# Cross-attention, ternary feed-forward, context attention and six local-attention layers

A Trainium2 kernel in raw Bass, and a series of changes to it. Each change is traced through the code, then its result is given.

The token tiles live in SBUF as `x_sb`, and each stage adds its result to them before `store` writes them out. In `local_layers` the vector engine first normalises the sixteen tiles into `x_in`, a view of `raw`, starting from a Ln/Exp estimate of `rstd` made by the scalar engine, and the tensor engine transposes them into PSUM. Six layers then run over four batches of two halves each; the work on one half overlaps the projections of the next, in a `Fori` loop whose first and last halves stand outside it. Sync loads weights, Pool rotates and shifts, the tensor engine multiplies and transposes, and the scalar and vector engines empty PSUM. Nothing orders the engines but semaphore counts, with thresholds computed from the half index `h`, the step index `q` and the layer.

## The inputs

The reference program's inputs, by name, type and shape:

~~~text
x: float32 [4, 512, 128]
ctx_1024: float32 [4, 77, 128]
mask_BxS2_bf1: bool [4, 77]
L0_xattn_Wq: float32 [128, 1024]
L0_xattn_Wk: float32 [128, 1024]
L0_xattn_Wv: float32 [128, 1024]
L0_xattn_Wo: float32 [1024, 128]
L0_xattn_bo: float32 [128]
L0_ffn_W1: float32 [512, 128]
L0_ffn_b1: float32 [512]
L0_ffn_W2: float32 [128, 512]
L0_ffn_b2: float32 [128]
L1_ffn_Wqkv: float32 [6, 128, 3072]
L1_ffn_q_scale: float32 [6, 64]
L1_ffn_k_scale: float32 [6, 64]
L1_ffn_Wo: float32 [6, 1024, 128]
L1_ffn_ln_g: float32 [6, 128]
L1_ffn_ln_b: float32 [6, 128]
L1_ffn_W1: float32 [6, 128, 682]
L1_ffn_b1: float32 [6, 682]
L1_ffn_W2: float32 [6, 341, 128]
L1_ffn_b2: float32 [6, 128]
~~~

## The kernel

This version passes the check below. Parts that the changes do not touch are left out, as marked.

~~~python
from contextlib import ExitStack
import numpy as np
import concourse.bass as bass
from concourse import mybir
ALU = mybir.AluOpType
ACT = mybir.ActivationFunctionType
F32 = mybir.dt.float32
BF16 = mybir.dt.bfloat16
U8 = mybir.dt.uint8
X_AXIS = mybir.AxisListType.X
P = 128
B, S, D = 4, 512, 128
M = 77
NT = S // P
TILES = B * NT
HEADS, DH = 16, 64
INNER = HEADS * DH
PAIRS = HEADS // 2
EPS = 1e-5
BANK = 512
ROUND = 1.5 * 2.0 ** 23
ds = bass.ds
def rsqrt_steps(eng, chain, y, v, t):
    chain(eng.tensor_tensor(t, y, y, ALU.mult))
    chain(eng.tensor_tensor(t, t, v, ALU.mult))
    chain(eng.tensor_scalar(t, t, -0.5, 1.5, ALU.mult, ALU.add))
    chain(eng.tensor_tensor(y, y, t, ALU.mult))
def cross_attention(nc, x_sb, ident, a):
    HB = 4
    NQ = HEADS // HB
    with ExitStack() as ctx:
        def sb(name, shape, dt=F32):
            return ctx.enter_context(nc.sbuf_tensor(name, shape, dt))
        def sem(name):
            return ctx.enter_context(nc.semaphore(name))
        ps = ctx.enter_context(nc.psum_tensor("ps_ca", [P, 8, BANK], F32))
# ... lines 37 to 84 left out
        E_CTX, E_WQ, E_K, E_V, E_A = 0, 1, 3, 3 + PAIRS, 3 + 2 * PAIRS
        E_VW = E_A + HEADS
        E_END = E_VW + B * NQ
# ... lines 88 to 91 left out
        def _(sp):
            sp.dma_start(ident[:, :], a["ident"]).then_inc(got["id"], 16)
            sp.dma_start(ctx_sb[:, :, :], a["ctx"].rearrange("b m d -> m b d")).then_inc(got["ctx"], 16)
            sp.dma_start(wq[:, :], a["wq"]).then_inc(got["wq"], 16)
            sp.dma_start(wk[:, :], a["wk"]).then_inc(got["wk"], 16)
            sp.dma_start(wv[:, :], a["wv"]).then_inc(got["wv"], 16)
            sp.dma_start(wo[:, :, :], a["wo"].rearrange("(c p) n -> p c n", p=P)).then_inc(got["wo"], 16)
        @block.gpsimd
        def _(pool):
            pool.memset(ones[:, :], 1.0).then_inc(rows_set, 1)
            pool.dma_start(x_sb[:, :, :], a["x"].rearrange("b (i p) d -> p (b i) d", p=P)).then_inc(got["x"], 16)
            pool.dma_start(mask_u8[:, :], a["mask"].rearrange("(o b) m -> o (b m)", o=1)).then_inc(got["mask"], 16)
            pool.dma_start(bo[:, :], a["bo"].rearrange("(o d) -> o d", o=1)).then_inc(got["bo"], 16)
# ... lines 105 to 123 left out
            def chain(ins):
                steps[0] += 1
                ins.then_inc(ln_chain, 1)
                dve.wait_ge(ln_chain, steps[0])
# ... lines 128 to 170 left out
        def _(act):
            act.wait_ge(ln_var, 1)
            act.activation(rstd[:, :], var[:, :], ACT.Ln).then_inc(ln_root, 1)
            act.wait_ge(ln_root, 1)
            act.activation(rstd[:, :], rstd[:, :], ACT.Exp, scale=-0.5).then_inc(ln_root, 1)
            for e in range(1, E_END, 2):
                act.wait_ge(made, e + 1)
                take_out(act, e, lambda o, i, s: act.activation(o, i, ACT.Copy, scale=s)).then_inc(odd_out, 1)
            with act.Fori(0, TILES) as n:
                act.wait_ge(xnT_made, n + 1)
                act.wait_ge(scores, n)
                act.activation(xnT[:, :], ps[:, 7, 0:P], ACT.Copy).then_inc(xnT_ready, 1)
                act.wait_ge(shifted, n + 1)
                act.activation(pr[:, :, :], pr[:, :, :], ACT.Exp).then_inc(expd, 1)
                act.wait_ge(o_made, n)
                for q in range(NQ):
                    act.wait_ge(turned, 4 * n + q + 1)
                    act.activation(prT[:, HB * q:HB * q + HB, :],
                                   ps[0:M, 4 + q % 2, :].rearrange("p (h t) -> p h t", h=HB), ACT.Copy).then_inc(turned_out, 1)
# ... lines 190 to 264 left out
def ternary_ffn(nc, x_sb, ident, a):
    H = 4 * D
    HC = H // P
    with ExitStack() as ctx:
        def sb(name, shape, dt=F32):
            return ctx.enter_context(nc.sbuf_tensor(name, shape, dt))
        def sem(name):
            return ctx.enter_context(nc.semaphore(name))
        ps_w = ctx.enter_context(nc.psum_tensor("ps_w", [P, 2, 2 * BANK], BF16))
        ps_s = ctx.enter_context(nc.psum_tensor("ps_s", [P, BANK], F32))
        ps_x = ctx.enter_context(nc.psum_tensor("ps_x", [P, 2 * BANK], BF16))
        ps_h = ctx.enter_context(nc.psum_tensor("ps_h", [P, BANK], F32))
        ps_t = ctx.enter_context(nc.psum_tensor("ps_t", [P, 2 * BANK], BF16))
        ps_y = ctx.enter_context(nc.psum_tensor("ps_y", [P, BANK], F32))
# ... lines 279 to 313 left out
        STEPS = 11
        block = ctx.enter_context(nc.Block())
        @block.sync
        def _(sp):
            sp.dma_start(w1[:, :, :], a["f0w1"].rearrange("(c p) d -> p c d", p=P)).then_inc(got_w, 16)
            sp.dma_start(w2[:, :], a["f0w2"]).then_inc(got_w, 16)
            sp.dma_start(b1[:, :], a["f0b1"].rearrange("(o n) -> o n", o=1).broadcast_to([P, H])).then_inc(got_b, 16)
            sp.dma_start(b2[:, :], a["f0b2"].rearrange("(o n) -> o n", o=1).broadcast_to([P, D])).then_inc(got_b, 16)
# ... lines 322 to 324 left out
            def chain(ins):
                steps[0] += 1
                ins.then_inc(chain_done, 1)
                dve.wait_ge(chain_done, steps[0])
# ... lines 329 to 386 left out
        def _(act):
            act.wait_ge(ln_var, 1)
            act.activation(rstd[:, :], var[:, :], ACT.Ln).then_inc(ln_root, 1)
            act.wait_ge(ln_root, 1)
            act.activation(rstd[:, :], rstd[:, :], ACT.Exp, scale=-0.5).then_inc(ln_root, 1)
            with act.Fori(0, TILES) as n:
                act.wait_ge(xqT_made, n + 1)
                act.activation(xqT[:, :], ps_x[:, 0:P], ACT.Copy).then_inc(xqT_ready, 1)
                act.wait_ge(h_biased, n + 1)
                act.activation(h[:, :], h[:, :], ACT.Gelu).then_inc(h_ready, 1)
                act.wait_ge(hqT_made, n + 1)
                act.activation(hqT[:, :, :], ps_t[:, 0:H].rearrange("p (c t) -> p c t", c=HC), ACT.Copy).then_inc(hqT_ready, 1)
        @block.tensor
        def _(pe):
            pe.wait_ge(wabs, 1)
            pe.matmul(ps_s[:, 0:2], ones[:, :], wsum[:, :], start=True, stop=True).then_inc(wsums, 1)
            for k, q in enumerate((w1q, w2q)):
                pe.wait_ge(wquant, k + 1)
                for c in range(HC):
                    last = pe.transpose(ps_w[:, k, c * P:(c + 1) * P], q[:, c * P:(c + 1) * P], ident_bf[:, :])
                last.then_inc(wturned, 1)
            pe.wait_ge(wready, 2)
            with pe.Fori(0, TILES) as n:
                pe.wait_ge(xq_ready, n + 1)
                pe.transpose(ps_x[:, 0:P], xq[:, :], ident_bf[:, :]).then_inc(xqT_made, 1)
                pe.wait_ge(xqT_ready, n + 1)
                pe.matmul(ps_h[:, :], xqT[:, :], w1T[:, :], start=True, stop=True).then_inc(h_made, 1)
                pe.wait_ge(hq_ready, n + 1)
                for c in range(HC):
                    last = pe.transpose(ps_t[:, c * P:(c + 1) * P], hq[:, c * P:(c + 1) * P], ident_bf[:, :])
                last.then_inc(hqT_made, 1)
                pe.wait_ge(hqT_ready, n + 1)
                for c in range(HC):
                    last = pe.matmul(ps_y[:, 0:D], hqT[:, c, :], w2T[:, c, :], start=(c == 0), stop=(c == HC - 1))
                last.then_inc(y_made, 1)
def context_attention(nc, x_sb, ident, a):
    with ExitStack() as ctx:
        def sb(name, shape, dt=F32):
            return ctx.enter_context(nc.sbuf_tensor(name, shape, dt))
        def sem(name):
            return ctx.enter_context(nc.semaphore(name))
        ps = ctx.enter_context(nc.psum_tensor("ps_xa", [P, 8, BANK], F32))
        PS_X, PS_S, PS_T, PS_O, PS_C = range(5)
# ... lines 430 to 451 left out
        def _(sp):
            sp.dma_start(ctx_sb[:, :, :], a["ctx"].rearrange("b m d -> m b d")).then_inc(got_ctx, 16)
        @block.vector
        def _(dve):
            steps = [0]
            def chain(ins):
                steps[0] += 1
                ins.then_inc(chain_done, 1)
                dve.wait_ge(chain_done, steps[0])
            for n in range(TILES):
                last = dve.bn_stats(stats[:, n, :], x_sb[:, n, :])
            chain(last)
            for n in range(TILES):
                last = dve.bn_aggr(mv[:, n, :], stats[:, n, :])
            chain(last)
            dve.tensor_scalar(var[:, :], mv[:, :, 1], EPS, None, ALU.add).then_inc(ln_var, 1)
            dve.wait_ge(ctx_turned, 1)
            dve.tensor_scalar(ctxT[:, :, :], ps[:, PS_C, 0:B * M].rearrange("p (b m) -> p b m", b=B), D ** -0.5, None,
                              ALU.mult).then_inc(ctxT_ready, 1)
            dve.wait_ge(ln_root, 2)
            dve.wait_ge(ln_var, 1)
            rsqrt_steps(dve, chain, rstd[:, :], var[:, :], tmp[:, :])
            with dve.Fori(0, TILES) as n:
                xt = x_sb[:, ds(n, 1), :].rearrange("p o d -> p (o d)")
                dve.wait_ge(xnT_made, n)
                dve.tensor_scalar(xn[:, :], xt, mv[:, ds(n, 1), 0], rstd[:, ds(n, 1)], ALU.subtract, ALU.mult).then_inc(xn_ready, 1)
                dve.wait_ge(scores, n + 1)
                dve.tensor_reduce(neg_mx[:, :], ps[:, PS_S, 0:M], X_AXIS, ALU.max, negate=True).then_inc(mx_ready, 1)
                dve.wait_ge(expd, n + 1)
                dve.reciprocal(rden[:, :], den[:, :]).then_inc(den_ready, 1)
                dve.wait_ge(o_made, n + 1)
                dve.wait_ge(den_ready, n + 1)
                dve.scalar_tensor_tensor(out=xt, in0=ps[:, PS_O, 0:D], scalar=rden[:, :], in1=xt,
                                         op0=ALU.mult, op1=ALU.add).then_inc(x_done, 1)
            dve.wait_ge(x_done, TILES)
        @block.scalar
        def _(act):
            act.wait_ge(ln_var, 1)
            act.activation(rstd[:, :], var[:, :], ACT.Ln).then_inc(ln_root, 1)
            act.wait_ge(ln_root, 1)
            act.activation(rstd[:, :], rstd[:, :], ACT.Exp, scale=-0.5).then_inc(ln_root, 1)
            with act.Fori(0, TILES) as n:
                act.wait_ge(xnT_made, n + 1)
                act.activation(xnT[:, :], ps[:, PS_X, 0:P], ACT.Copy).then_inc(xnT_ready, 1)
                act.wait_ge(mx_ready, n + 1)
                act.wait_ge(turned, n)
                act.activation(pr[:, :], ps[:, PS_S, 0:M], ACT.Exp, bias=neg_mx[:, :], accum_out=den[:, :]).then_inc(expd, 1)
                act.wait_ge(turned, n + 1)
                act.activation(prT[:, :], ps[0:M, PS_T, 0:P], ACT.Copy).then_inc(prT_ready, 1)
        @block.tensor
        def _(pe):
            pe.wait_ge(got_ctx, 16)
            for b in range(B):
                last = pe.transpose(ps[:, PS_C, b * M:(b + 1) * M], ctx_sb[:, b, :], ident[0:M, 0:M])
            last.then_inc(ctx_turned, 1)
            pe.wait_ge(ctxT_ready, 1)
            with pe.Fori(0, B) as b:
                with pe.Fori(0, NT) as i:
                    n = b * NT + i
                    pe.wait_ge(xn_ready, n + 1)
                    pe.transpose(ps[:, PS_X, 0:P], xn[:, :], ident[:, :]).then_inc(xnT_made, 1)
                    pe.wait_ge(xnT_ready, n + 1)
                    pe.wait_ge(expd, n)
                    pe.matmul(ps[:, PS_S, 0:M], xnT[:, :], ctxT[:, ds(b, 1), :].rearrange("p b m -> p (b m)"),
                              start=True, stop=True).then_inc(scores, 1)
                    pe.wait_ge(expd, n + 1)
                    pe.transpose(ps[0:M, PS_T, 0:P], pr[:, :], ident[:, :]).then_inc(turned, 1)
                    pe.wait_ge(prT_ready, n + 1)
                    pe.wait_ge(x_done, n)
                    pe.matmul(ps[:, PS_O, 0:D], prT[:, :], ctx_sb[:, ds(b, 1), :].rearrange("m b d -> m (b d)"),
                              start=True, stop=True).then_inc(o_made, 1)
L = 6
WIN = 32
HALF = S // 2
FF = 341
FF_ROWS = (128, 128, FF - 256)
QKV = 3 * INNER
WINDOWS = ((1, 2, 5, 6), (0, 3, 4, 7))
QUAD = 4
STEPS = HEADS // QUAD
NORM_SCALE = 2.0 ** 20
def local_layers(nc, x_sb, ident, a):
    with ExitStack() as ctx:
        def sb(name, shape, dt=F32):
            return ctx.enter_context(nc.sbuf_tensor(name, shape, dt))
        def sem(name):
            return ctx.enter_context(nc.semaphore("l_" + name))
        ps = ctx.enter_context(nc.psum_tensor("ps_l", [P, 8, BANK], F32))
        PB_S, PB_T, PB_O, PB_P, PB_Q = 0, 2, 3, 5, 7
# ... lines 541 to 568 left out
        mx = sb("mx_l", [P, 2, 2 * QUAD])
        den = sb("den_l", [P, 2, 2 * QUAD])
        pr = sb("pr_l", [P, 2, 2 * QUAD, 64])
        prT = sb("prT_l", [P, QUAD, P])
        o = sb("o_l", [P, 2, QUAD, DH])
        oT = sb("oT", [P, PAIRS, HALF])
        stats = sb("stats_l", [P, TILES, 6])
        mv = sb("mv_l", [P, TILES, 2])
        var = sb("var_l", [P, TILES])
        rstd = sb("rstd_l", [P, TILES])
        tmp = sb("tmp_l", [P, TILES])
        x_in = raw[:, 0, :].rearrange("p (n d) -> p n d", n=TILES)
        xc = sb("xc", [P, HALF])
        xc2 = sb("xc2", [P, HALF])
        vr = sb("vr", [P, HALF])
        rs = sb("rs", [P, HALF])
        gate = sb("gate", [P, 3, HALF])
        hid = sb("hid", [P, 3, HALF])
        got_c, got_ffn = sem("got_constants"), sem("got_ffn")
        got_qkv = [sem("got_qkv_even"), sem("got_qkv_odd")]
        set_done, x_turned, x_new = sem("set_done"), sem("x_turned"), sem("x_new")
        xs_ready, tab_ready, proj_made, sq_ready, proj_out = (
            sem(n) for n in ("xs_ready", "tab_ready", "proj_made", "sq_ready", "proj_out"))
        n2_done, n2_ready, n_root, rn_step, scaled = (sem(n) for n in ("n2_done", "n2_ready", "n_root", "rn_step", "scaled"))
        rot_step, rotated, qk_turned, qk_out, k_before, v_moved = (
            sem(n) for n in ("rot_step", "rotated", "qk_turned", "qk_out", "k_before", "v_moved_first"))
        v_moved = [v_moved, sem("v_moved_second")]
        scores, mx_done, shifted, expd, summed, rden_done = (
            sem(n) for n in ("scores", "mx_done", "shifted", "expd", "summed", "rden_done"))
        p_turned, p_out, pv_made, o_out, o_turned, oT_out = (
            sem(n) for n in ("p_turned", "p_out", "pv_made", "o_out", "o_turned", "oT_out"))
        attn_made, mid_ready, mean_made, centred, squared, var_made, var_ready, ln_root, ln_step, ln_ready = (
            sem(n) for n in ("attn_made", "mid_ready", "mean_made", "centred", "squared", "var_made", "var_ready",
                             "ln_root", "ln_step", "ln_ready"))
        hid_made, gated, hid_ready, y_made = (sem(n) for n in ("hid_made", "gated", "hid_ready", "y_made"))
        gate_begins, weigh_begins, move_begins = sem("gate_begins"), sem("weigh_begins"), sem("move_begins")
        in_chain, in_var, in_root, in_ready = (sem(n) for n in ("in_chain", "in_var", "in_root", "in_ready"))
        f_turned, f_done = sem("f_turned"), sem("f_done")
        N_CONST = 7 + 2 * 3
        N_FFN = 8 + 1 + 2
        HALVES = 2 * B * L
        block = ctx.enter_context(nc.Block())
        def layer(n):
            return n // B
        def later(eng, s, value):
            if not isinstance(value, int) or value > 0:
                eng.wait_ge(s, value)
        @block.sync
        def _(sp):
            def constant(dst, src):
                sp.dma_start(dst, src).then_inc(got_c, 16)
            constant(tabs[:, :, :, :], a["tabs"])
            constant(wm[:, :, :], a["wmask"])
            for k, name in enumerate(("qs", "ks")):
                constant(gains[:, :, k, :], a[name].rearrange("(o l) d -> o l d", o=1).broadcast_to([P, L, DH]))
            with nc.allow_non_contiguous_dma(reason="a few small vectors, once"):
                constant(lng[:, :], a["lng"].rearrange("l d -> d l"))
                constant(lnb[:, :], a["lnb"].rearrange("l d -> d l"))
                constant(b2[:, :], a["b2"].rearrange("l d -> d l"))
                for g in range(2):
                    for c, r in enumerate(FF_ROWS):
                        f0 = g * FF + c * P
                        constant(b1[0:r, :, 3 * g + c], a["b1"][:, f0:f0 + r].rearrange("l f -> f l"))
            with sp.Fori(0, L // 2) as l2:
                for odd in range(2):
                    l = 2 * l2 + odd
                    sp.dma_start(wqkv[:, odd, :], a["wqkv"][ds(l, 1)].rearrange("l p n -> p (l n)")).then_inc(got_qkv[odd], 16)
                    sp.wait_ge(x_new, 2 * 8 * (l + 1))
                    for hh in range(2):
                        for g in range(2):
                            src = a["lwo"][ds(l, 1)].rearrange("l (g j hh par d) n -> g hh par d (l j) n", g=2, j=2, hh=2, par=2)
                            for par in range(2):
                                c = 4 * g + 2 * par
                                sp.dma_start(wo[DH * hh:DH * hh + DH, c:c + 2, :], src[g, hh, par]).then_inc(got_ffn, 16)
                    sp.dma_start(w1[:, :], a["w1"][ds(l, 1)].rearrange("l p n -> p (l n)")).then_inc(got_ffn, 16)
                    sp.dma_start(w2[:, 0:2, :], a["w2"][ds(l, 1), 0:2 * P, :].rearrange("l (c p) n -> p (l c) n", p=P)).then_inc(got_ffn, 16)
                    sp.dma_start(w2[0:FF_ROWS[2], 2, :], a["w2"][ds(l, 1), 2 * P:FF, :].rearrange("l p n -> p (l n)")).then_inc(got_ffn, 16)
        V_MOVES = (4, 5)
        def moved(n, u):
            return 16 * V_MOVES[u] * (n + 1)
        def shift_values(eng, n, u, t):
            h = 2 * n + u
            later(eng, pv_made, STEPS * (h - 1))
            eng.wait_ge(proj_out, 12 * h + 6 * t + 6)
            eng.sem_inc(move_begins, 1)
            moves = [((0, 96, 128, v[0:32, u, 0]), (1, 0, 96, v[32:128, u, 0])),
                     ((0, 0, 64, v[32:96, u, 1]), (1, 96, 128, v[0:32, u, 1]))][t]
            if u == 1 and t == 0:
                moves += ((0, 64, 96, v[96:128, 0, 1]),)
            for slot, p0, p1, src in moves:
                eng.dma_start(vs[p0:p1, u, slot, :], src).then_inc(v_moved[u], 16)
        @block.gpsimd
        def _(pool):
            pool.wait_ge(got_c, 16 * N_CONST)
            def tables(n, u):
                h = 2 * n + u
                later(pool, rotated, 2 * (h - 1))
# ... lines 666 to 671 left out
            def rotate(n, u, t):
                h = 2 * n + u
                T = 2 * h + t
# ... lines 675 to 677 left out
                for k in range(2):
                    r = raw[:, t, k * INNER:(k + 1) * INNER].rearrange("p (h d) -> p h d", d=DH)
                    w = rot[:, t, k * INNER:(k + 1) * INNER].rearrange("p (h d) -> p h d", d=DH)
                    pool.tensor_tensor(w, r, tab[:, u, 2 * k, t:t + 1, :].broadcast_to([P, HEADS, DH]), ALU.mult).then_inc(rot_step, 1)
                    pool.wait_ge(rot_step, 4 * T + 2 * k + 1)
                    pool.tensor_tensor(r, r, tab[:, u, 2 * k + 1, t:t + 1, :].broadcast_to([P, HEADS, DH]), ALU.mult).then_inc(rot_step, 1)
                    pool.wait_ge(rot_step, 4 * T + 2 * k + 2)
                r = raw[:, t, :].rearrange("p (h c d) -> p h c d", c=2, d=DH // 2)
                w = rot[:, t, :].rearrange("p (h c d) -> p h c d", c=2, d=DH // 2)
                pool.tensor_tensor(w[:, :, 0, :], w[:, :, 0, :], r[:, :, 1, :], ALU.add)
                pool.tensor_tensor(w[:, :, 1, :], w[:, :, 1, :], r[:, :, 0, :], ALU.add).then_inc(rotated, 1)
            def half(n, u):
                tables(n, u)
                shift_values(pool, n, u, 0)
                rotate(n, u, 0)
                shift_values(pool, n, u, 1)
                rotate(n, u, 1)
            half(0, 0)
            with pool.Fori(0, B * L - 1) as n:
                half(n, 1)
                half(n + 1, 0)
            half(B * L - 1, 1)
        @block.vector
        def _(dve):
            setup, steps = [0], [0]
            def chain(ins):
                steps[0] += 1
                ins.then_inc(in_chain, 1)
                dve.wait_ge(in_chain, steps[0])
            for n in range(TILES):
                last = dve.bn_stats(stats[:, n, :], x_sb[:, n, :])
            chain(last)
            for n in range(TILES):
                last = dve.bn_aggr(mv[:, n, :], stats[:, n, :])
            chain(last)
            dve.tensor_scalar(var[:, :], mv[:, :, 1], EPS, None, ALU.add).then_inc(in_var, 1)
            dve.wait_ge(in_root, 2)
            dve.wait_ge(in_var, 1)
            rsqrt_steps(dve, chain, rstd[:, :], var[:, :], tmp[:, :])
            for n in range(TILES):
                dve.tensor_scalar(x_in[:, n, :], x_sb[:, n, :], mv[:, n, 0:1], rstd[:, n:n + 1], ALU.subtract, ALU.mult).then_inc(in_ready, 1)
            def set_up(ins):
                setup[0] += 1
                ins.then_inc(set_done, 1)
            set_up(dve.memset(mean_w[:, :], 1.0 / D))
            set_up(dve.tensor_copy(ident_bf[:, :], ident[:, :]))
            set_up(dve.memset(kT[:, 0, :, 0:WIN], 0.0))
# ... lines 725 to 727 left out
            set_up(dve.memset(xmid[DH:P, 0:1], 0.0))
            dve.memset(mx[:, :, :], 0.0).then_inc(shifted, 1)
            dve.wait_ge(got_c, 16 * N_CONST)
            for k in range(2):
                for j in range(2 * QUAD):
                    set_up(dve.tensor_copy(wmask[:, k, j, :], wm[:, 1 if k == 0 and j >= QUAD else 0, :]))
            dve.wait_ge(set_done, setup[0])
            for n in range(B):
                for u in range(2):
# ... lines 737 to 746 left out
            def norms(n, u, t, j):
                T = 2 * (2 * n + u) + t
                dve.wait_ge(sq_ready, 4 * T + j + 1)
                dve.tensor_reduce(n2[:, t, 8 * j:8 * j + 8], sq[:, j % 2, :].rearrange("p (h d) -> p h d", d=DH),
                                  X_AXIS, ALU.add).then_inc(n2_done, 1)
            def norms_ready(n, u, t):
                T = 2 * (2 * n + u) + t
                dve.wait_ge(n2_done, 4 * T + 4)
                dve.tensor_scalar(n2[:, t, :], n2[:, t, :], 1e-24, NORM_SCALE, ALU.max, ALU.mult).then_inc(n2_ready, 1)
            def scale(n, u, t):
                T = 2 * (2 * n + u) + t
# ... lines 758 to 762 left out
                dve.wait_ge(rn_step, 4 * T + 2)
                dve.tensor_scalar(z, z, -0.5 * NORM_SCALE ** 0.5, 1.5 * NORM_SCALE ** 0.5, ALU.mult, ALU.add).then_inc(rn_step, 1)
                dve.wait_ge(rn_step, 4 * T + 3)
                dve.tensor_tensor(y, y, z, ALU.mult).then_inc(rn_step, 1)
# ... lines 767 to 770 left out
            def shift(n, u, s):
# ... lines 772 to 780 left out
                dve.tensor_tensor(pr[:, s % 2, :, :], sc, mx[:, s % 2, :].unsqueeze(2).broadcast_to([P, 2 * QUAD, 64]),
                                  ALU.subtract).then_inc(shifted, 1)
            def sums(n, u, s):
                q = STEPS * (2 * n + u) + s
                dve.wait_ge(expd, q + 1)
                dve.tensor_reduce(den[:, s % 2, :], pr[:, s % 2, :, :], X_AXIS, ALU.add).then_inc(summed, 1)
                dve.wait_ge(summed, q + 1)
                dve.reciprocal(den[:, s % 2, :], den[:, s % 2, :]).then_inc(rden_done, 1)
            def take_o(n, u, s):
# ... lines 790 to 793 left out
                dve.tensor_tensor(o[:, :, :, :], ps[:, PB_O:PB_O + 2, 0:QUAD * DH].rearrange("p w (h d) -> p w h d", d=DH),
                                  den[:, s % 2, :].rearrange("p (w h) -> p w h", w=2).unsqueeze(3).broadcast_to([P, 2, QUAD, DH]),
                                  ALU.mult).then_inc(o_out, 1)
            def tail(n, u, more):
                h = 2 * n + u
# ... lines 799 to 801 left out
                dve.wait_ge(attn_made, h + 1)
                dve.tensor_tensor(xmid[0:DH, lo], ps[0:DH, PB_S, 0:HALF], slot[0:DH, lo], ALU.add).then_inc(mid_ready, 1)
                dve.tensor_tensor(xmid[DH:P, hi], ps[DH:P, PB_S, 0:HALF], slot[DH:P, hi], ALU.add).then_inc(mid_ready, 1)
                dve.wait_ge(mean_made, h + 1)
                dve.wait_ge(mid_ready, 2 * h + 2)
                dve.tensor_tensor(xc[:, :], xmid[:, lo], ps[:, PB_S + 1, 0:HALF], ALU.subtract).then_inc(centred, 1)
                dve.wait_ge(var_made, h + 1)
                dve.tensor_scalar(vr[:, :], ps[:, PB_S + 1, HALF:2 * HALF], EPS, None, ALU.add).then_inc(var_ready, 1)
                k = [0]
                def step(ins):
                    k[0] += 1
                    ins.then_inc(ln_step, 1)
                    dve.wait_ge(ln_step, 5 * h + k[0])
                dve.wait_ge(ln_root, 2 * h + 2)
# ... lines 816 to 819 left out
                dve.tensor_scalar(xc[:, :], xc[:, :], lng[:, ds(layer(n), 1)], lnb[:, ds(layer(n), 1)],
                                  ALU.mult, ALU.add).then_inc(ln_ready, 1)
                for c, r in enumerate(FF_ROWS):
                    dve.wait_ge(gated, 3 * h + c + 1)
                    bank = (PB_S, PB_S + 1, PB_O)[c]
                    dve.scalar_tensor_tensor(out=hid[0:r, c, :], in0=ps[0:r, bank, 0:HALF],
                                             scalar=b1[0:r, ds(layer(n), 1), c], in1=gate[0:r, c, :],
                                             op0=ALU.add, op1=ALU.mult).then_inc(hid_ready, 1)
                dve.wait_ge(y_made, h + 1)
                if more:
                    dve.wait_ge(xs_ready, h + 2)
                for p, cols in ((slice(0, DH), lo), (slice(DH, P), hi)):
                    dve.scalar_tensor_tensor(out=slot[p, cols], in0=ps[p, PB_O + 1, 0:HALF], scalar=b2[p, ds(layer(n), 1)],
                                             in1=xmid[p, cols], op0=ALU.add, op1=ALU.add).then_inc(x_new, 1)
            def half(bn, bu, an, au):
                A, B_ = an is not None, bn is not None
                if A:
                    take_x(an, au)
                if B_:
                    shift(bn, bu, 0)
                if A:
                    for j in range(4):
                        norms(an, au, 0, j)
                    norms_ready(an, au, 0)
                if B_:
                    sums(bn, bu, 0)
                    shift(bn, bu, 1)
                if A:
                    scale(an, au, 0)
                if B_:
                    sums(bn, bu, 1)
                    take_o(bn, bu, 0)
                    shift(bn, bu, 2)
                if A:
                    norms(an, au, 1, 0)
                    norms(an, au, 1, 1)
                if B_:
                    sums(bn, bu, 2)
                    take_o(bn, bu, 1)
                    shift(bn, bu, 3)
                if A:
                    norms(an, au, 1, 2)
                    norms(an, au, 1, 3)
                    norms_ready(an, au, 1)
                if B_:
                    sums(bn, bu, 3)
                    take_o(bn, bu, 2)
                if A:
                    scale(an, au, 1)
                if B_:
                    take_o(bn, bu, 3)
                    tail(bn, bu, A)
# ... lines 872 to 877 left out
            for n in range(TILES):
                dve.wait_ge(f_turned, n + 1)
                k = 2 * (n % 4)
                xt = x_sb[:, n, :].rearrange("p (w d) -> p w d", w=2)
                dve.tensor_tensor(xt, xt, ps[:, k:k + 2, 0:DH], ALU.add).then_inc(f_done, 1)
            dve.wait_ge(f_done, TILES)
        @block.scalar
        def _(act):
            act.wait_ge(in_var, 1)
            act.activation(rstd[:, :], var[:, :], ACT.Ln).then_inc(in_root, 1)
            act.wait_ge(in_root, 1)
            act.activation(rstd[:, :], rstd[:, :], ACT.Exp, scale=-0.5).then_inc(in_root, 1)
            act.wait_ge(set_done, 5 + B + 4 * QUAD)
            def take_proj(n, u, t, j):
                h = 2 * n + u
                T = 2 * h + t
                k = 6 * T + j
                bank = ps[:, PB_P + j % 2, :]
                act.wait_ge(proj_made, k + 1)
                if j < 4:
                    later(act, n2_done, 4 * T + j - 1)
                    act.activation(sq[:, j % 2, :], bank, ACT.Square).then_inc(sq_ready, 1)
                    later(act, rotated, T - 1)
                    act.activation(raw[:, t, j * BANK:(j + 1) * BANK], bank, ACT.Copy).then_inc(proj_out, 1)
                else:
                    later(act, pv_made, STEPS * (h - 1))
                    later(act, v_moved[u], moved(n - 1, u))
                    if u == 0:
                        later(act, v_moved[1], moved(n - 1, 1))
                    act.activation(v[:, u, t, (j - 4) * BANK:(j - 3) * BANK], bank, ACT.Copy).then_inc(proj_out, 1)
            def norm_roots(n, u, t):
                T = 2 * (2 * n + u) + t
                act.wait_ge(n2_ready, T + 1)
                later(act, scaled, T - 1)
                act.activation(rn[:, t, :], n2[:, t, :], ACT.Ln).then_inc(n_root, 1)
                act.wait_ge(n_root, 2 * T + 1)
                act.activation(rn[:, t, :], rn[:, t, :], ACT.Exp, scale=-0.5).then_inc(n_root, 1)
            def take_qk(n, u, t):
                h = 2 * n + u
                T = 2 * h + t
                later(act, scores, STEPS * (h - 1))
                if u == 1 and t == 0:
                    act.wait_ge(qk_out, 4 * T)
                    act.activation(kT[:, 1, :, 0:WIN], kT[:, 0, :, HALF:HALF + WIN], ACT.Copy).then_inc(k_before, 1)
                for g in range(4):
                    act.wait_ge(qk_turned, 4 * T + g + 1)
                    src = ps[:, PB_Q, :].rearrange("p (c t) -> p c t", c=4)
                    pairs = slice(4 * (g % 2), 4 * (g % 2) + 4)
                    dst = qT[:, u, pairs, t * P:(t + 1) * P] if g < 2 else kT[:, u, pairs, WIN + t * P:WIN + (t + 1) * P]
                    act.activation(dst, src, ACT.Copy).then_inc(qk_out, 1)
            def exps(n, u, s):
                q = STEPS * (2 * n + u) + s
                act.wait_ge(shifted, q + 2)
                act.activation(pr[:, s % 2, :, :], pr[:, s % 2, :, :], ACT.Exp).then_inc(expd, 1)
            def take_p(n, u, s):
                q = STEPS * (2 * n + u) + s
                act.wait_ge(p_turned, q + 1)
                act.wait_ge(pv_made, q)
                act.activation(prT[:, :, :], ps[:, PB_T, :].rearrange("p (h t) -> p h t", h=QUAD), ACT.Copy).then_inc(p_out, 1)
            def take_oT(n, u, s):
                h = 2 * n + u
# ... lines 939 to 944 left out
                for c in range(2):
                    y = src[:, 1, c].rearrange("p (a e t) -> p a e t", a=2, e=2)
                    last = act.activation(dst[:, c].rearrange("p a (e t) -> p a e t", e=4)[:, :, 0:4:3, :], y, ACT.Copy)
                last.then_inc(oT_out, 1)
            def tail_ln(n, u):
                h = 2 * n + u
                act.wait_ge(centred, h + 1)
                act.activation(xc2[:, :], xc[:, :], ACT.Square).then_inc(squared, 1)
                act.wait_ge(var_ready, h + 1)
                act.activation(rs[:, :], vr[:, :], ACT.Ln).then_inc(ln_root, 1)
                act.wait_ge(ln_root, 2 * h + 1)
                act.activation(rs[:, :], rs[:, :], ACT.Exp, scale=-0.5).then_inc(ln_root, 1)
            def tail_gate(n, u):
                h = 2 * n + u
                for c, r in enumerate(FF_ROWS):
                    act.wait_ge(hid_made, 3 * h + c + 1)
                    act.sem_inc(gate_begins, 1)
                    bank = (PB_S, PB_S + 1, PB_O)[c]
                    act.activation(gate[0:r, c, :], ps[0:r, bank, HALF:2 * HALF], ACT.Gelu,
                                   bias=b1[0:r, ds(layer(n), 1), 3 + c]).then_inc(gated, 1)
            def half(bn, bu, an, au):
                A, B_ = an is not None, bn is not None
                if A:
# ... lines 968 to 1011 left out
                half(n, 1, n + 1, 0)
            half(B * L - 1, 0, B * L - 1, 1)
            half(B * L - 1, 1, None, None)
        @block.tensor
        def _(pe):
            for h in range(2 * B):
                pe.wait_ge(in_ready, 2 * h + 2)
                for t in range(2):
                    last = pe.transpose(ps[:, h, t * P:(t + 1) * P], x_in[:, 2 * h + t, :], ident[:, :])
                last.then_inc(x_turned, 1)
            pe.wait_ge(set_done, 5 + B + 4 * QUAD)
            pe.wait_ge(x_new, 4 * B)
            def project(n, u, t, j):
                h = 2 * n + u
                k = 12 * h + 6 * t + j
                if t == 0 and j == 0:
                    pe.wait_ge(xs_ready, h + 1)
                    pe.wait_ge(got_qkv[0], 16 * (layer(n) // 2) + 16)
                    later(pe, got_qkv[1], 16 * ((layer(n) + 1) // 2))
                later(pe, proj_out, k - 1)
                w = wqkv[:, layer(n) % 2, j * BANK:(j + 1) * BANK] if isinstance(n, int) else \
                    wqkv[:, ds(layer(n) % 2, 1), j * BANK:(j + 1) * BANK].rearrange("p o n -> p (o n)")
                pe.matmul(ps[:, PB_P + j % 2, :], xs[:, u, t * P:(t + 1) * P], w, start=True, stop=True).then_inc(proj_made, 1)
            def turn_qk(n, u, t):
                T = 2 * (2 * n + u) + t
                pe.wait_ge(rotated, T + 1)
                for g in range(4):
                    later(pe, qk_out, 4 * T + g)
                    for c in range(4):
                        last = pe.transpose(ps[:, PB_Q, c * P:(c + 1) * P], rot[:, t, (4 * g + c) * P:(4 * g + c + 1) * P], ident[:, :])
                    last.then_inc(qk_turned, 1)
            def score(n, u, s):
                h = 2 * n + u
                q = STEPS * h + s
                g2, par = s // 2, s % 2
                if s == 0:
                    pe.wait_ge(qk_out, 8 * h + 8)
                    if u == 1:
                        pe.wait_ge(k_before, n + 1)
                    pe.wait_ge(x_new, 4 * B + 2 * h)
                pe.wait_ge(shifted, q)
                bank = ps[:, PB_S + s % 2, :]
                pe.matmul(bank, ident_bf[:, :], wmask[:, u, :, :].rearrange("p w j -> p (w j)"), start=True, stop=False,
                          skip_group_check=True)
                rows = slice(DH * par, DH * par + DH)
                for xy in range(2):
                    for j in range(QUAD):
# ... lines 1059 to 1062 left out
                                             kT[rows, u, 4 * g2 + j, WIN * w:WIN * w + 64],
                                             start=False, stop=True, skip_group_check=True)
                last.then_inc(scores, 1)
            def turn_p(n, u, s):
                q = STEPS * (2 * n + u) + s
                pe.wait_ge(expd, q + 1)
                pe.wait_ge(p_out, q)
                pe.wait_ge(oT_out, q if s == 0 else q - 1)
                p2 = pr[:, s % 2, :, :].rearrange("p w j -> p (w j)")
                for j in range(QUAD):
                    out = ps[:, PB_T, j * P:(j + 1) * P]
                    y1 = (QUAD + j + 1) * 64
                    pe.transpose(out, p2[:, y1 - P:y1], ident[:, :])
                    last = pe.transpose(out[0:64, :], p2[:, j * 64:(j + 1) * 64], ident[:, :])
                last.then_inc(p_turned, 1)
            def weigh(n, u, s):
                h = 2 * n + u
                q = STEPS * h + s
                g2, par = s // 2, s % 2
                if s == 0:
                    pe.wait_ge(proj_out, 12 * h + 12)
                    pe.wait_ge(v_moved[u], moved(n, u))
                pe.wait_ge(p_out, q + 1)
                pe.wait_ge(o_out, q)
                pe.sem_inc(weigh_begins, 1)
                places = ((v[:, u, 0], vs[:, u, 1], v[:, u, 1], vs[:, u, 0]),
                          (vs[:, u, 0], v[:, u, 0], vs[:, u, 1], v[:, u, 1]))
                for xy in range(2):
                    rows = slice(DH * xy, DH * xy + DH)
                    for j in range(QUAD):
                        head = 8 * g2 + 2 * j + par
# ... lines 1094 to 1099 left out
            def turn_o(n, u, s):
                q = STEPS * (2 * n + u) + s
                pe.wait_ge(o_out, q + 1)
                pe.wait_ge(p_out, q + 2 if s < STEPS - 1 else q + 1)
                later(pe, oT_out, q)
                for xy in range(2):
# ... lines 1106 to 1109 left out
            def tail_ln(n, u):
                h = 2 * n + u
                pe.wait_ge(oT_out, STEPS * h + STEPS)
                pe.wait_ge(got_ffn, 16 * N_FFN * layer(n) + 16 * N_FFN)
                pe.wait_ge(shifted, STEPS * h + STEPS + 1)
                for c in range(PAIRS):
                    last = pe.matmul(ps[:, PB_S, 0:HALF], wo[:, c, :], oT[:, c, :], start=(c == 0), stop=(c == PAIRS - 1))
# ... lines 1117 to 1121 left out
            def tail_ffn(n, u):
                h = 2 * n + u
                pe.wait_ge(ln_ready, h + 1)
                pe.wait_ge(o_out, STEPS * h + STEPS)
                for c, r in enumerate(FF_ROWS):
                    bank = (PB_S, PB_S + 1, PB_O)[c]
# ... lines 1128 to 1135 left out
            def half(bn, bu, an, au):
                A, B_ = an is not None, bn is not None
# ... lines 1138 to 1170 left out
                    tail_ln(bn, bu)
                if A:
                    turn_qk(an, au, 1)
                if B_:
                    tail_ffn(bn, bu)
            half(None, None, 0, 0)
            with pe.Fori(0, B * L - 1) as n:
                half(n, 0, n, 1)
                half(n, 1, n + 1, 0)
            half(B * L - 1, 0, B * L - 1, 1)
            half(B * L - 1, 1, None, None)
            pe.wait_ge(x_new, 4 * B + 2 * HALVES)
            for n in range(TILES):
# ... lines 1184 to 1187 left out
                pe.transpose(ps[:, k, 0:DH], xT[0:DH, b, t * P:(t + 1) * P], ident[0:DH, 0:DH])
                pe.transpose(ps[:, k + 1, 0:DH], xT[DH:P, b, t * P + 1:(t + 1) * P + 1], ident[DH:P, DH:P]).then_inc(f_turned, 1)
def store(nc, x_sb, out):
    with nc.semaphore("stored") as stored, nc.Block() as block:
        @block.sync
        def _(sp):
            sp.dma_start(out.rearrange("b (i p) d -> p (b i) d", p=P), x_sb[:, :, :]).then_inc(stored, 16)
            sp.wait_ge(stored, 16)
def program(nc, a, out, stages=4):
    with nc.sbuf_tensor("x_sb", [P, TILES, D], F32) as x_sb, nc.sbuf_tensor("ident", [P, P], F32) as ident:
# ... lines 1198 to 1205 left out
NAMES = {
# ... lines 1207 to 1232 left out
def kernel(**inputs):
# ... lines 1234 to 1238 left out
    args = {k[3:]: nc.dram_tensor(k, v.shape, mybir.dt.from_np(v.dtype), kind="ExternalInput").ap()
            for k, v in arrays.items()}
    out = nc.dram_tensor("out", (B, S, D), F32, kind="ExternalOutput").ap()
# ... lines 1242 to 1244 left out
~~~

## The check

Each version is built for the chip and then run in the instruction-level simulator with its race detector on. The run must end, and the outputs must be finite and agree with the reference within bounds. A version can fail by a data race (a PSUM bank conflict among them), a semaphore race, a deadlock, NaN or inf, wrong values, a read of memory that it has not written, or a refusal by the build. The simulator fills memory that was never written with NaN and refuses most reads of bytes that still belong to an earlier tile.

## Change 1, to the kernel above

This one passes the check and is taken as given; a later change starts from it.

~~~diff
--- before.py
+++ after.py
@@ -958,7 +958,6 @@
                 h = 2 * n + u
                 for c, r in enumerate(FF_ROWS):
                     act.wait_ge(hid_made, 3 * h + c + 1)
-                    act.sem_inc(gate_begins, 1)
                     bank = (PB_S, PB_S + 1, PB_O)[c]
                     act.activation(gate[0:r, c, :], ps[0:r, bank, HALF:2 * HALF], ACT.Gelu,
                                    bias=b1[0:r, ds(layer(n), 1), 3 + c]).then_inc(gated, 1)
~~~

## Change 2, to the kernel above

~~~diff
--- before.py
+++ after.py
@@ -1066,8 +1066,8 @@
             def turn_p(n, u, s):
                 q = STEPS * (2 * n + u) + s
                 pe.wait_ge(expd, q + 1)
-                pe.wait_ge(p_out, q)
-                pe.wait_ge(oT_out, q if s == 0 else q - 1)
+                later(pe, p_out, q)
+                later(pe, oT_out, q if s == 0 else q - 1)
                 p2 = pr[:, s % 2, :, :].rearrange("p w j -> p (w j)")
                 for j in range(QUAD):
                     out = ps[:, PB_T, j * P:(j + 1) * P]
@@ -1083,7 +1083,7 @@
                     pe.wait_ge(proj_out, 12 * h + 12)
                     pe.wait_ge(v_moved[u], moved(n, u))
                 pe.wait_ge(p_out, q + 1)
-                pe.wait_ge(o_out, q)
+                later(pe, o_out, q)
                 pe.sem_inc(weigh_begins, 1)
                 places = ((v[:, u, 0], vs[:, u, 1], v[:, u, 1], vs[:, u, 0]),
                           (vs[:, u, 0], v[:, u, 0], vs[:, u, 1], v[:, u, 1]))
@@ -1174,7 +1174,9 @@
                 if B_:
                     tail_ffn(bn, bu)
             half(None, None, 0, 0)
-            with pe.Fori(0, B * L - 1) as n:
+            half(0, 0, 0, 1)
+            half(0, 1, 1, 0)
+            with pe.Fori(1, B * L - 1) as n:
                 half(n, 0, n, 1)
                 half(n, 1, n + 1, 0)
             half(B * L - 1, 0, B * L - 1, 1)
~~~

The change turns three tensor-engine waits in `turn_p` and `weigh` into `later` calls and takes the first iteration out of the tensor engine's `Fori` loop as two plain `half` calls. Two things are to be checked: whether `later` omits only waits whose threshold is zero, and whether the unrolled calls and `pe.Fori(1, B * L - 1)` issue every half once, in order, with the same semaphore counts.

`later` calls `eng.wait_ge` when `value` is not a Python integer or is above zero, so it drops a wait only for an integer of 0 or less. In `turn_p` and `weigh`, `q = STEPS * (2 * n + u) + s`. With `n = 0, u = 0` the dropped waits are `p_out` and `o_out` at `q = 0`, and `oT_out` at `s = 0` (threshold 0) and `s = 1` (threshold `q - 1 = 0`). No threshold is negative, and a count of 0 holds from the start. Inside the loop `n` is not an integer and every wait stays; at `n = 23`, `q` is at least 184.

`half(0, 0, 0, 1)` and `half(0, 1, 1, 0)` are the loop body at `n = 0`. `pe.Fori(1, B * L - 1)` runs 1 to 22, and the two closing calls take 23, so the calls number 1 + 2 + 44 + 2 = 49, as with 23 trips. For an integer, `project` indexes `wqkv[:, layer(n) % 2, ...]`, slot 0 for `n` of 0 and 1, the slot that `ds` selects. The `then_inc` calls are unconditional, so every other engine sees the same counts.

Verdict: it passes the check.

Result: the version passed the check.

## Change 3, to the kernel above

~~~diff
--- before.py
+++ after.py
@@ -1027,7 +1027,7 @@
                 if t == 0 and j == 0:
                     pe.wait_ge(xs_ready, h + 1)
                     pe.wait_ge(got_qkv[0], 16 * (layer(n) // 2) + 16)
-                    later(pe, got_qkv[1], 16 * ((layer(n) + 1) // 2))
+                    pe.wait_ge(got_qkv[1], 16 * ((layer(n) + 1) // 2) + 1)
                 later(pe, proj_out, k - 1)
                 w = wqkv[:, layer(n) % 2, j * BANK:(j + 1) * BANK] if isinstance(n, int) else \
                     wqkv[:, ds(layer(n) % 2, 1), j * BANK:(j + 1) * BANK].rearrange("p o n -> p (o n)")
@@ -1049,7 +1049,7 @@
                     if u == 1:
                         pe.wait_ge(k_before, n + 1)
                     pe.wait_ge(x_new, 4 * B + 2 * h)
-                pe.wait_ge(shifted, q)
+                later(pe, shifted, q)
                 bank = ps[:, PB_S + s % 2, :]
                 pe.matmul(bank, ident_bf[:, :], wmask[:, u, :, :].rearrange("p w j -> p (w j)"), start=True, stop=False,
                           skip_group_check=True)
~~~

The change makes the wait on `got_qkv[1]` in `project` unconditional with a threshold one higher, and turns the wait on `shifted` in `score` into a `later` call. Two things are to be checked: whether the sync engine can issue the loads that bring `got_qkv[1]` to each threshold without needing `x_new` counts that follow from that `project`, and whether `later` omits only a zero threshold on `shifted`.

`project(0, 0, 0, 0)` is in layer 0, so its new threshold on `got_qkv[1]` is 16 * 0 + 1 = 1. That count comes from sync's `wqkv[:, odd, :]` load for `l = 1`, issued once `x_new` reaches 2 * 8 * 1 = 16, a count that this `project` itself follows through `pe.wait_ge(x_new, 4 * B)`. The load therefore goes out, with `.then_inc(got_qkv[odd], 16)`. The Trainium skill's page "DMA: Bandwidth & Descriptors" says that only the full 16 means all data landed; the count climbs in parts. A wait for 1 can pass part-way through that load: a semaphore race. The bytes are not harmed here, since layer 0 reads slot 0 of `wqkv`, but the check refuses the wait.

A second fault lies later. In layer 1 the threshold is 17, which needs the `l = 3` load; sync issues it after `x_new` reaches 48, when layer 1 is finished. That circle would also hang a chip, but layer 0's wait is met first.

In `score`, `later` can drop only an integer threshold of 0, which holds anyway. The race on `got_qkv[1]` remains.

Verdict: it fails with a semaphore race.

Result: the version failed with a semaphore race.

~~~text
SemaphoreRace: PE (I-3358) waits for semaphore $169 l_got_qkv_odd >= 1, which can be met part-way through SP (I-1286) (incremented it to 16): on hardware the wait may pass before all of it has landed.
~~~

## Change 4, on top of change 1

~~~diff
--- before.py
+++ after.py
@@ -1014,9 +1014,8 @@
         @block.tensor
         def _(pe):
             for h in range(2 * B):
-                pe.wait_ge(in_ready, 2 * h + 2)
                 for t in range(2):
-                    last = pe.transpose(ps[:, h, t * P:(t + 1) * P], x_in[:, 2 * h + t, :], ident[:, :])
+                    last = pe.transpose(ps[:, h, t * P:(t + 1) * P], x_sb[:, 2 * h + t, :], ident[:, :])
                 last.then_inc(x_turned, 1)
             pe.wait_ge(set_done, 5 + B + 4 * QUAD)
             pe.wait_ge(x_new, 4 * B)
~~~

The change makes the tensor engine's opening transposes read `x_sb` instead of `x_in` and removes their wait on `in_ready`, while the vector engine still computes `x_in`. Two things are to be checked: whether the vector engine's writes of `x_in` into `raw` are ordered before `take_proj` writes `raw`, and whether the layers compute the reference's values from `x_sb` as their input.

`x_in` is `raw[:, 0, :]`, 2048 columns for sixteen tiles. Its sixteen `tensor_scalar` writes stand ahead of the `set_up` instructions in the vector engine's queue, which the Trainium skill's page "PSUM — Partial Sum Buffer" calls strict FIFO. `take_proj` runs behind `act.wait_ge(set_done, 5 + B + 4 * QUAD)`, 25 counts, and behind `proj_made`, whose projections follow `pe.wait_ge(x_new, 4 * B)`. The writes to `raw` stay in order, and the transposes no longer read it.

The version it starts from feeds the layers `(x_sb - mean) * rstd` and agrees with the reference, so the reference's layers take normalised rows. `x_sb` is a residual sum: `context_attention` writes it with `op1=ALU.add` and `in1=xt`, and keeps its own normalised rows in `xn`.

The layers do not cancel the difference. `xmid` adds the old `slot` to the attention result, and the new `slot` adds `xmid` to the feed-forward result, so the input travels through all six layers. The closing loop then adds that stream to `x_sb`. The output carries raw rows where normalised rows belong, and its values are wrong.

Verdict: it gives wrong values.

Result: the version gave wrong values.

~~~text
output 0 (4, 512, 128): relative error 1.290e-01 (under 2e-2 is asked for); farthest at (0, 201, 46): -26.611366271972656 for -19.172632217407227
~~~
